# A change to a kernel

A Trainium2 kernel in raw Bass. Each change is traced through the code before it is run; then its result is given, and at the end why.

## The inputs

From the reference program:

~~~python
kernel_name = 'mk_metaformer_d1_conv_nchw256_r4_142b62'
_drawn_inputs = setup_inputs
def setup_inputs(seed: int=0):
    np.random.seed(seed)
    _w = jnp.asarray
    def _rec_inputs():
        import jax
        import jax.numpy as jnp
        _gk = jax.random.key(seed)
        x = -0.0003929 + 0.9999 * jax.random.normal(jax.random.fold_in(_gk, 1), (16, 64, 32, 32), jnp.float32)
        return x
    x = _rec_inputs()
    def _L0_conv_setup():
        import jax, jax.numpy as jnp
        import numpy as np
        from jax import lax
        DN = ('NCHW', 'OHWI', 'NCHW')
        key = jax.random.key(seed)
        k1, k2 = jax.random.split(key)
        N, C_IN, H, W, C_OUT, K = (16, 64, 32, 32, 64, 3)
        x = jax.random.normal(k1, (N, C_IN, H, W), dtype=jnp.float32)
        stdv = 1.0 / np.sqrt(C_IN * K * K)
        weight = jax.random.uniform(k2, (C_OUT, K, K, C_IN), dtype=jnp.float32, minval=-stdv, maxval=stdv)
        return {'x': x, 'weight': weight}
    _L0_conv_all = _L0_conv_setup()
    _L0_conv_in = {k: v for k, v in _L0_conv_all.items() if k in ('weight',)}
    del _L0_conv_all
    def _L0_ffn_setup():
        import math
        import jax, jax.numpy as jnp
        import numpy as np
        CAPACITY_FACTOR = 1.25
        TOP_K = 2
        LN_EPS = 1e-05
        def _layer_norm(x, gamma, beta):
            mu = jnp.mean(x, axis=-1, keepdims=True)
            var = jnp.var(x, axis=-1, keepdims=True)
            return (x - mu) * jax.lax.rsqrt(var + LN_EPS) * gamma + beta
        key = jax.random.key(seed)
        ks = jax.random.split(key, 4)
        B, S, D, F, E = (8, 1024, 64, 128, 8)
        x = jax.random.normal(ks[0], (B, S, D), dtype=jnp.float32)
        Wr = jax.random.normal(ks[1], (D, E), dtype=jnp.float32) / np.sqrt(D)
        br = jnp.zeros((E,), jnp.float32)
        W1 = jax.random.normal(ks[2], (E, D, F), dtype=jnp.float32) / np.sqrt(D)
        b1 = jnp.zeros((E, F), jnp.float32)
        W2 = jax.random.normal(ks[3], (E, F, D), dtype=jnp.float32) / np.sqrt(F)
        b2 = jnp.zeros((E, D), jnp.float32)
        gamma = jnp.ones((D,), jnp.float32)
        beta = jnp.zeros((D,), jnp.float32)
        return {'x': x, 'Wr': Wr, 'br': br, 'W1': W1, 'b1': b1, 'W2': W2, 'b2': b2, 'gamma': gamma, 'beta': beta}
    _L0_ffn_all = _L0_ffn_setup()
    _L0_ffn_in = {k: v for k, v in _L0_ffn_all.items() if k in ('Wr', 'br', 'W1', 'b1', 'W2', 'b2', 'gamma', 'beta')}
    del _L0_ffn_all
    return {'x': x, 'L0_conv_weight': _L0_conv_in['weight'], 'L0_ffn_Wr': _L0_ffn_in['Wr'], 'L0_ffn_br': _L0_ffn_in['br'], 'L0_ffn_W1': _L0_ffn_in['W1'], 'L0_ffn_b1': _L0_ffn_in['b1'], 'L0_ffn_W2': _L0_ffn_in['W2'], 'L0_ffn_b2': _L0_ffn_in['b2'], 'L0_ffn_gamma': _L0_ffn_in['gamma'], 'L0_ffn_beta': _L0_ffn_in['beta']}
def setup_inputs(seed=0):
    import zlib
    import numpy as np
    out = dict(_drawn_inputs(seed))
    spreads = {'L0_ffn_br': (0.0, 0.1),
     'L0_ffn_b1': (0.0, 0.8),
     'L0_ffn_b2': (0.0, 0.8),
     'L0_ffn_gamma': (1.0, 0.6),
     'L0_ffn_beta': (0.0, 0.8)}
    factors = {'L0_ffn_Wr': 8.0}
    for name, (base, spread) in spreads.items():
        noise = np.random.default_rng([zlib.crc32(name.encode()), seed]).standard_normal(out[name].shape)
        drawn = base * np.exp(spread * noise) if base else spread * noise
        out[name] = jnp.asarray(drawn.astype(out[name].dtype))
    for name, factor in factors.items():
        out[name] = (out[name] * factor).astype(out[name].dtype)
    return out
~~~

## The kernel

This version passes the check below. Parts that the changes do not touch are left out, as marked.

~~~python
from contextlib import ExitStack
import numpy as np
import concourse.bass as bass
from concourse import mybir
N_IMG, CH, H, W = 16, 64, 32, 32
TOK = H * W
PAIRS = N_IMG // 2
EXPERTS, FFN = 8, 128
HALF = TOK // 2
ROWS_HALF = H // 2
PW = W + 2
PADDED = (H + 2) * PW
REGIONS = 2 * PADDED
QUARTER = TOK // 4
EPS_LN = 1e-5
CAPACITY = float(-(-N_IMG * TOK * 5 // (4 * EXPERTS)))
RSTD_SCALE = 128.0
W1_SCALE = 64.0
C_CENTER, C_SUM, C_IOTA8, C_PART, C_EYE, C_ONES = 0, 128, 160, 168, 169, 185
C_LOAD = C_ONES + 128
C32 = C_LOAD + 16
C_NEGMEAN, C_SPREAD, C_ID16 = 0, 128, 640
C16 = C_ID16 + 64
GROUP = [(0, 1), (2, 3), (4, 5), (6, 7)]
GROUPS = len(GROUP)
SQ_SLOTS = 3
GROUP += [(PAIRS + p,) for p in range(PAIRS)]
GROUP_OF = {n: g for g, members in enumerate(GROUP) for n in members}
VAR_AT = {2: 0, 4: 1}
SPREAD_AT = {3: (0, 1), 5: (2,), 6: (3,)}
EARLY = 4
FILL_START, FILL_CONV, FILL_SPREAD, FILL_UP, FILL_LAST = 7, 4, 17, (3, 6, 3), (6, 18)
MAGIC = float(0x5F3759DF)
ZERO_OF = [0, 1, 1, 1, 2, 2, 2, 2]
def constants():
    c = np.zeros((128, C32), np.float32)
    for b in (0, 64):
        c[b:b + 64, C_CENTER + b:C_CENTER + b + 64] = np.eye(64) - 1.0 / CH
        c[b:b + 64, C_SUM + b // 64] = 1.0 / CH
    c[:, C_IOTA8:C_IOTA8 + 8] = np.arange(8) - 8
    c[:, C_PART] = np.arange(128)
    c[0:16, C_EYE:C_EYE + 16] = np.eye(16)
    c[:, C_ONES:C_ONES + 128] = 1.0
    c[:, C_LOAD:C_LOAD + 16] = TOK / CAPACITY
    d = np.zeros((128, C16), np.float16)
    for b in (0, 64):
        d[b:b + 64, C_NEGMEAN + b:C_NEGMEAN + b + 64] = -1.0 / CH
    for j in range(4):
        for b in (0, 1):
            for part in (0, 2):
                d[32 * j + part + b, C_SPREAD + 128 * j + 64 * b:C_SPREAD + 128 * j + 64 * b + 64] = 1 / RSTD_SCALE
    d[0:64, C_ID16:C_ID16 + 64] = np.eye(64)
    return c, d
def metaformer(nc, x, conv_w, Wr, br, W1, b1, W2, b2, gamma, beta, const32, const16, out):
    F32, F16, I32, F8 = mybir.dt.float32, mybir.dt.float16, mybir.dt.int32, mybir.dt.float8e4
    ALU, ACT, AX = mybir.AluOpType, mybir.ActivationFunctionType, mybir.AxisListType
    LO, HI = slice(0, 64), slice(64, 128)
    IMG = (LO, HI)
    x_pairs = x.rearrange("(q b) c h w -> q (b c) (h w)", b=2)
    out_pairs = out.rearrange("(q b) c h w -> q (b c) (h w)", b=2)
    with ExitStack() as ctx:
        def sb(name, shape, dt=F32):
            return ctx.enter_context(nc.sbuf_tensor(name, shape, dt))
        def sem(name):
            return ctx.enter_context(nc.semaphore(name))
        xs = sb("xs", [128, PAIRS, TOK])
        us = sb("us", [128, PAIRS, TOK])
        conv16 = sb("conv16", [128, PAIRS, TOK], F16)
        split = sb("split", [128, PAIRS, 2, TOK], F16)
        signs = sb("signs", [128, PAIRS, REGIONS], F8)
        stack = sb("stack", [128, 3, 2, REGIONS], F8)
        zeros = sb("zeros", [128, HALF], F16)
        edge = sb("edge", [128, PADDED], F16)
        uh = sb("uh", [128, 2, TOK], F16)
        ul = sb("ul", [128, 2, TOK], F16)
        sq = sb("sq", [128, SQ_SLOTS, TOK])
        hid = signs[:].rearrange("q p n -> q (p n)").bitcast(F32)[:, 0:4 * TOK]\
            .rearrange("q (k b n) -> q k b n", k=2, b=2)
        var_t = sb("var_t", [128, HALF])
        stat = sb("stat", [128, 4, 16, 2])
        rstd_s = sb("rstd_s", [128, 16, 32], F16)
        rstd_t = sb("rstd_t", [128, 2, HALF], F16)
        c32 = sb("c32", [128, C32])
        c16 = sb("c16", [128, C16], F16)
        cw = sb("cw", [64, 3, 3, 64])
        cws = sb("cws", [64, 3, 3, 64], F16)
# ... lines 87 to 109 left out
        top8 = sb("top8", [N_IMG, 8])
        top8_at = sb("top8_at", [N_IMG, 8], mybir.dt.uint32)
        top_shifted = sb("top_shifted", [N_IMG, 2])
        top_exp = sb("top_exp", [N_IMG, 2])
        diag = sb("diag", [N_IMG, 2, 2, N_IMG])
        picks = sb("picks", [128, 2, N_IMG])
        offs = sb("offs", [1, 2, 32], I32)
        hot = sb("hot", [EXPERTS, 32])
        wden = sb("wden", [EXPERTS, 2, N_IMG])
        b1sel = sb("b1sel", [128, 32])
        b2sel = sb("b2sel", [128, PAIRS])
        ps = ctx.enter_context(nc.psum_tensor("ps", [128, 8, 512], F32))
        cen_ps = [(ps[:, b, :], ps[:, c, :]) for b, c in ((0, 1), (5, 6), (0, 1), (4, 7)) + ((0, 1),) * (PAIRS - 4)]
        conv_ps = [ps[:, b:b + 2, :] for b in (2,) * (PAIRS - 1) + (0,)]
        var_ps = ps[:, 4, :]
        spread_ps = [ps[:, b:b + 2, :] for b in (5,) * (PAIRS - 3) + (2, 5, 2)]
        misc_ps = ps[:, 7, :]
        picks_ps = (ps[:, 5, 0:32], ps[:, 6, 0:32])
        b1_ps = ps[:, 4, 0:32]
        b2_ps = ps[:, 7, 112:112 + PAIRS]
        hid_ps = (ps[:, 0:2, :], ps[:, 2:4, :])
        y_ps = ps[:, 5:7, :]
        def out_spread_ps(p, h):
            return ps[:, 7, :] if p < PAIRS - 2 else ps[:, 2 * (PAIRS - 1 - p) + h, :]
        s_x0 = [sem(f"x_half_loaded{h}") for h in range(2)]
        s_x = [sem(f"x_loaded{p}") for p in range(PAIRS)]
        s_c32 = sem("const32_loaded")
        s_c16c = sem("const16_loaded")
        s_cw = sem("conv_weights_loaded")
        s_w1 = sem("w1_loaded")
        s_w2 = sem("w2_loaded")
# ... lines 141 to 153 left out
        s_sign = sem("signs_done")
        s_keep = sem("centred_kept")
        s_edge = sem("edge_products")
        s_prod0 = sem("first_products_done")
        s_prod = sem("products_done")
        s_stack = [sem(f"stacked{b}") for b in range(3)]
        s_conv = sem("conv_done")
        s_c16 = sem("conv16_done")
        s_cc = sem("conv_centred")
        s_xc = sem("residual_centred")
        s_sq = sem("squares_done")
# ... lines 165 to 172 left out
        s_sp = sem("rstd_spread")
        s_u = sem("tokens_done")
        s_uh = sem("token_high")
        s_ul = sem("token_low")
        s_split = [sem(f"token_split{p}") for p in range(PAIRS)]
        s_ublk = sem("token_sums")
        s_route_pe = sem("route_products")
        s_route = {n: sem(n) for n in (
            "logits", "shift1", "weights1", "relief", "scaled", "shift2", "shift3", "top", "inverse",
            "diagonals", "offsets", "picks", "hot", "dense", "biases")}
        s_route_act = sem("route_scalar_steps")
        s_res = sem("residual_done")
# ... lines 185 to 196 left out
        def padded(ap):
            return ap.rearrange("q (r c) -> q r c", c=PW)
        @block.sync
        def _(sp):
            for h in range(2):
                at = slice(h * HALF, (h + 1) * HALF)
                sp.dma_start(xs[:, 0, at], x_pairs[0][:, at]).then_inc(s_x0[h], 16)
            for p in range(1, 4):
                sp.dma_start(xs[:, p, :], x_pairs[p]).then_inc(s_x[p], 16)
            def load_weights(p):
                if p == 1:
                    for b in range(2):
                        sp.dma_start(w1f[IMG[b], :, :], W1.rearrange("e d f -> d e f")).then_inc(s_w1, 16)
                elif p == 2:
                    sp.dma_start(w2f[:], W2.rearrange("e f d -> f e d")).then_inc(s_w2, 16)
                    sp.dma_start(b2f[:], b2).then_inc(s_w2, 16)
                elif p == 3:
                    sp.dma_start(b1f[:], b1).then_inc(s_w, 16)
                    sp.dma_start(brs[:], br.rearrange("(o e) -> o e", o=1).broadcast_to([N_IMG, EXPERTS]))\
                        .then_inc(s_w, 16)
                elif p in (4, 5):
                    b = IMG[p - 4]
                    sp.dma_start(wr[b, :], Wr).then_inc(s_w, 16)
                    sp.dma_start(gam[b, :], gamma.rearrange("(d o) -> d o", o=1)).then_inc(s_w, 16)
                    sp.dma_start(bet[b, :], beta.rearrange("(d o) -> d o", o=1)).then_inc(s_w, 16)
            def stack_signs(p, b):
                shifted = signs[IMG[b], p, 1:PADDED].rearrange("q (o n) -> q o n", o=1)\
                    .broadcast_to([64, 2, PADDED - 1])
                dst = stack[IMG[1 - b], p % 3, b, :].rearrange("q (o n) -> q o n", o=2)[:, :, 0:PADDED - 1]
                sp.dma_start(dst, shifted).then_inc(s_stack[p % 3], 16)
            def stack_own(p, b, regions):
                at = slice(PADDED * regions[0], PADDED * (regions[-1] + 1))
                sp.dma_start(stack[IMG[b], p % 3, b, at], signs[IMG[b], p, at]).then_inc(s_stack[p % 3], 16)
# ... lines 230 to 245 left out
            def split_pair(p):
                sp.wait_ge(s_ul, p + 1)
                for b in range(2):
                    sp.dma_start(split[IMG[b], p, b, :], uh[IMG[b], p % 2, :]).then_inc(s_split[p], 16)
                    sp.dma_start(split[IMG[1 - b], p, b, :], ul[IMG[b], p % 2, :]).then_inc(s_split[p], 16)
# ... lines 251 to 265 left out
            for h in range(2):
                at = slice(h * HALF, (h + 1) * HALF)
                if h == 0:
                    sp.wait_ge(s_o_pool, 3)
# ... lines 270 to 272 left out
            sp.wait_ge(s_out, 16 * (PAIRS + 1))
        @block.tensor
        def _(pe):
            def centre(p, h):
                if p == 0:
                    pe.wait_ge(s_x0[h], 16)
                elif h == 0:
                    pe.wait_ge(s_x[p], 16)
                if p == 0 and h == 0:
                    pe.wait_ge(s_c32, 16)
                if p == 3 and h == 1:
                    pe.wait_ge(s_cw_done, 1)
                elif h == 0 and p in (2, 4):
                    pe.wait_ge(s_keep, p - 1)
                elif h == 0 and p > 4:
                    pe.wait_ge(s_keep, p)
                nc.tensor.matmul(cen_ps[p][h], c32[:, C_CENTER:C_CENTER + 128],
                                 xs[:, p, h * HALF:(h + 1) * HALF], start=True, stop=True).then_inc(s_cen, 1)
            def turn_conv_weights():
                pe.wait_ge(s_cw_ord, 6)
                pe.wait_ge(s_c16c, 16)
                tr = misc_ps[:, 0:384].bitcast(F16).rearrange("q (n o) -> q n o", o=64)
                n = 0
                for b in range(2):
                    for r in range(3):
                        for h in range(2):
                            mm = nc.tensor.transpose(tr[:, n, :], cwo[:, b, r, h, :, :].rearrange("o t i -> o (t i)"),
                                                     c16[0:64, C_ID16:C_ID16 + 64])
                            n += 1
                mm.then_inc(s_cw_tr, 1)
            def convolve(p, halves=(0, 1)):
                if 0 in halves:
                    pe.wait_ge(s_stack[p % 3], 64 * (p // 3 + 1) + (32 if p % 3 == 0 else 0))
                if p == 0:
                    pe.wait_ge(s_cw_done, 1)
                for h in halves:
                    if 1 <= p < PAIRS - 1:
                        pe.wait_ge(s_xc, 2 * (p - 1) + h + 1)
                    elif p == PAIRS - 1:
                        pe.wait_ge(s_keep, PAIRS)
                    for r in range(3):
                        for t in range(2):
                            for b in range(2):
                                rows = padded(stack[:, p % 3, b, t * PADDED:(t + 1) * PADDED])
                                at = ROWS_HALF * h + r
                                mm = nc.tensor.matmul(conv_ps[p][IMG[b], h, :], cwT[:, b, r, t, :],
                                                      rows[:, at:at + ROWS_HALF, t:t + W],
                                                      start=(r == 0 and t == 0), stop=(r == 2 and t == 1),
                                                      skip_group_check=True)
                    mm.then_inc(s_conv, 1)
            def centre_conv(p):
                for h in range(2):
                    pe.wait_ge(s_c16, 2 * p + h + 1)
                    mm = nc.tensor.matmul(conv_ps[p][:, h, :], c16[:, C_NEGMEAN:C_NEGMEAN + 128],
                                          conv16[:, p, h * HALF:(h + 1) * HALF], start=False, stop=True,
                                          skip_group_check=True)
                    mm.then_inc(s_cc, 1)
            def variances(g):
                pairs = len(GROUP[g])
                pe.wait_ge(s_sq, GROUP[g][-1] + 1 + (g == len(GROUP) - 1))
                if g == 0:
                    pe.wait_ge(s_keep, 4)
                else:
                    pe.wait_ge(s_vt, g)
                run = pairs * QUARTER
                for j in range(4):
                    at = j * run % TOK
                    runs = sq[:, GROUP[g][j * run // TOK] % SQ_SLOTS, at:at + run]
                    mm = nc.tensor.matmul(var_ps[32 * j:32 * j + 32, 0:run], c32[:, C_SUM:C_SUM + 32],
                                          runs, start=True, stop=True)
                mm.then_inc(s_var, 1)
            def spread(p):
                g = GROUP_OF[p]
                if p == GROUP[g][0]:
                    pe.wait_ge(s_rt, g + 1)
                if p == 0:
                    pe.wait_ge(s_keep, 2)
                elif p < PAIRS - 3:
                    pe.wait_ge(s_u, p)
                elif p == PAIRS - 3:
                    pe.wait_ge(s_xc, 2 * (PAIRS - 1))
                else:
                    pe.wait_ge(s_u, p - 1)
                for h in range(2):
                    if len(GROUP[g]) == 1:
                        for j in range(2):
                            q = 2 * h + j
                            mm = nc.tensor.matmul(spread_ps[p][:, h, j * QUARTER:(j + 1) * QUARTER],
                                                  c16[:, C_SPREAD + 128 * q:C_SPREAD + 128 * (q + 1)],
                                                  rstd_t[:, g % 2, 0:QUARTER], start=True, stop=True)
                    else:
                        q = 2 * (p - GROUP[g][0]) + h
                        mm = nc.tensor.matmul(spread_ps[p][:, h, :],
                                              c16[:, C_SPREAD + 128 * q:C_SPREAD + 128 * (q + 1)],
                                              rstd_t[:, g % 2, :], start=True, stop=True)
                mm.then_inc(s_sp, 1)
            def fill(n, bank=4):
                for i in range(n):
                    nc.tensor.matmul(ps[:, bank, :], zeros[:, 0:128], zeros[:], start=True, stop=True)
            pe.wait_ge(s_zero_v, 1)
            fill(FILL_START)
            for p in range(4):
                for h in range(2):
                    centre(p, h)
                if p == 0:
                    turn_conv_weights()
            fill(FILL_CONV, 2)
            for p in range(PAIRS - 1):
                convolve(p, (0,))
                if p == 6:
                    variances(2)
                convolve(p, (1,))
                if p + 4 < PAIRS:
                    centre(p + 4, 0)
                centre_conv(p)
                if p + 4 < PAIRS:
                    centre(p + 4, 1)
                for q in SPREAD_AT.get(p, ()):
                    spread(q)
                if p in VAR_AT:
                    variances(VAR_AT[p])
            convolve(PAIRS - 1)
            centre_conv(PAIRS - 1)
            spread(4)
            spread(5)
            variances(GROUPS - 1)
            fill(FILL_SPREAD, 0)
            spread(6)
            spread(7)
            pe.wait_ge(s_ublk, 3)
            pe.wait_ge(s_w, 16 * 8)
            nc.tensor.matmul(misc_ps[0:N_IMG, 0:8], ublk[:].rearrange("q b n -> q (b n)"), wr[:],
                             start=True, stop=True).then_inc(s_route_pe, 1)
            fill(FILL_UP[0], 0)
            pe.wait_ge(s_route["weights1"], 1)
            nc.tensor.matmul(misc_ps[0:N_IMG, 8:16], c32[0:N_IMG, C_LOAD:C_LOAD + N_IMG], weight[:, 0, :],
                             start=True, stop=True).then_inc(s_route_pe, 1)
            fill(FILL_UP[1], 0)
            for i in (1, 0):
                pe.wait_ge(s_route["diagonals"], 2 - i)
                nc.tensor.matmul(picks_ps[i], c32[0:N_IMG, C_ONES:C_ONES + 128],
                                 diag[:, i, :, :].rearrange("q k n -> q (k n)"), start=True,
                                 stop=True).then_inc(s_route_pe, 1)
            fill(FILL_UP[2], 0)
            def chosen_b1():
                pe.wait_ge(s_route["hot"], 1)
                nc.tensor.matmul(b1_ps, b1f[:], hot[:], start=True, stop=True).then_inc(s_route_pe, 1)
            def chosen_b2():
                pe.wait_ge(s_route["dense"], 2)
                for b in range(2):
                    mm = nc.tensor.matmul(b2_ps[IMG[b], :], b2f[:], wden[:, 0, b * PAIRS:(b + 1) * PAIRS],
                                          start=True, stop=True)
                mm.then_inc(s_route_pe, 1)
            def up(p, k, b):
                u = 2 * (2 * p + k) + b
                e = pe.value_load(offs[0:1, 0, k * 16 + b * PAIRS + p:k * 16 + b * PAIRS + p + 1],
                                  min_val=0, max_val=(EXPERTS - 1) * 2 * FFN)
                if k == 0:
                    pe.wait_ge(s_split[p], 64)
                if u >= 2:
                    pe.wait_ge(s_gelu, u - 1)
                table = w1s[:].rearrange("q e s f -> q (e s f)")
                for h in range(2):
                    for part in range(2):
                        mm = nc.tensor.matmul(hid_ps[b][:, h, :], table[:, bass.ds(e + part * FFN, FFN)],
                                              split[:, p, b, h * HALF:(h + 1) * HALF],
                                              start=(part == 0), stop=(part == 1))
                mm.then_inc(s_up, 1)
            def down(p, k, halves=(0, 1)):
                if 0 in halves:
                    pe.wait_ge(s_gelu, 2 * (2 * p + k) + 2)
                    pe.wait_ge(s_w2s, 4 * p + 2 * k + 2)
                    if k == 0 and p >= 1:
                        pe.wait_ge(s_z, p)
                for h in halves:
                    for b in range(2):
                        mm = nc.tensor.matmul(y_ps[IMG[b], h, :], w2sel[:, k, b, p, :],
                                              hid[:, k, b, h * HALF:(h + 1) * HALF],
                                              start=(k == 0), stop=(k == 1), skip_group_check=True)
                    mm.then_inc(s_down, 1)
            def spread_out(p, h):
                if h == 0:
                    pe.wait_ge(s_rt, GROUPS + p + 1)
                if p == 0 and h == 0:
                    pe.wait_ge(s_route["biases"], 2)
                if 1 <= p + h and p < PAIRS - 2:
                    pe.wait_ge(s_zr, 2 * p + h)
                to = out_spread_ps(p, h)
                for j in range(2):
                    q = 2 * h + j
                    mm = nc.tensor.matmul(to[:, j * QUARTER:(j + 1) * QUARTER],
                                          c16[:, C_SPREAD + 128 * q:C_SPREAD + 128 * (q + 1)],
                                          rstd_t[:, (GROUPS + p) % 2, 0:QUARTER],
                                          start=True, stop=True)
                mm.then_inc(s_sp2, 1)
            pe.wait_ge(s_w1l, 1)
            pe.wait_ge(s_route["offsets"], 1)
            last = PAIRS - 1
            for p in range(PAIRS):
                up(p, 0, 0)
                if p == 0:
                    chosen_b1()
                up(p, 0, 1)
                if p == 0:
                    chosen_b2()
                if p >= 1:
                    down(p - 1, 1)
                up(p, 1, 0)
                if p >= 2:
                    spread_out(p - 2, 0)
                up(p, 1, 1)
                if p >= 2:
                    spread_out(p - 2, 1)
                if p < last:
                    down(p, 0)
                if 1 <= p < last:
                    variances(GROUPS + p - 1)
            down(last, 0, (0,))
            variances(GROUPS + last - 1)
            down(last, 0, (1,))
            down(last, 1)
            fill(FILL_LAST[0], 0)
            variances(GROUPS + last)
            for h in range(2):
                spread_out(last - 1, h)
            fill(FILL_LAST[1], 0)
            for h in range(2):
                spread_out(last, h)
        @block.scalar
        def _(act):
            act.dma_start(c32[:], const32).then_inc(s_c32, 16)
            act.dma_start(cw[:], conv_w).then_inc(s_cw, 16)
            act.dma_start(c16[:], const16).then_inc(s_c16c, 16)
            act.wait_ge(s_cw, 16)
            nc.scalar.activation(cws[:], cw[:], ACT.Sign).then_inc(s_cw_sign, 1)
            def centred_parts(p):
                if p != 3:
                    at = (0, 1) if p != 1 else (5, 6)
                    return [(slice(0, H), slice(0, TOK), ps[:, at[0]:at[1] + 1, :].rearrange("q h n -> q (h n)"))]
                return [(slice(h * ROWS_HALF, (h + 1) * ROWS_HALF), slice(h * HALF, (h + 1) * HALF), cen_ps[p][h])
                        for h in range(2)]
            def signs_of(p):
                act.wait_ge(s_zero, 1 + ZERO_OF[p])
                grid = padded(signs[:, p, 0:PADDED])[:, 1:1 + H, 1:1 + W]
                if p == 0:
                    for h in range(2):
                        act.wait_ge(s_cen, h + 1)
                        nc.scalar.activation(grid[:, h * ROWS_HALF:(h + 1) * ROWS_HALF, :],
                                             cen_ps[p][h].rearrange("q (r c) -> q r c", c=W), ACT.Sign,
                                             saturate=False).then_inc(s_sign0, 1)
                else:
                    act.wait_ge(s_cen, 2 * p + 2)
                    for rows, cols, centred in centred_parts(p):
                        sign = nc.scalar.activation(grid[:, rows, :], centred.rearrange("q (r c) -> q r c", c=W),
                                                    ACT.Sign, saturate=False)
                    sign.then_inc(s_sign, 1)
                for rows, cols, centred in centred_parts(p):
                    keep = nc.scalar.activation(us[:, p, cols], centred, ACT.Copy)
                keep.then_inc(s_keep, 1)
            def keep_conv(p, halves=(0, 1)):
                for h in halves:
                    act.wait_ge(s_conv, 2 * p + h + 1)
                    nc.scalar.activation(conv16[:, p, h * HALF:(h + 1) * HALF], conv_ps[p][:, h, :],
                                         ACT.Copy).then_inc(s_c16, 1)
            def square(n, h=None):
                if n < PAIRS:
                    act.wait_ge(s_xc, 2 * n + 2)
                else:
                    act.wait_ge(s_z, n - PAIRS + (h or 0) + 1)
                if n >= SQ_SLOTS and not h:
                    act.wait_ge(s_var, GROUP_OF[n - SQ_SLOTS] + 1)
                at = slice(0, TOK) if h is None else slice(h * HALF, (h + 1) * HALF)
                nc.scalar.activation(sq[:, n % SQ_SLOTS, at], us[:, n % PAIRS, at], ACT.Square).then_inc(s_sq, 1)
            def token_high(p):
                act.wait_ge(s_u, p + 1)
                if p >= 2:
                    act.wait_ge(s_split[p - 2], 64)
                nc.scalar.activation(uh[:, p % 2, :], us[:, p, :], ACT.Copy).then_inc(s_uh, 1)
            for p in range(4):
                signs_of(p)
            for p in range(PAIRS - 1):
# ... lines 554 to 558 left out
                if p == 1:
                    act.wait_ge(s_w1, 32)
                    nc.scalar.activation(w1s[:, :, 0, :], w1f[:], ACT.Copy, scale=W1_SCALE).then_inc(s_w1h, 1)
                elif p in (4, 5):
                    token_high(p - 4)
            keep_conv(PAIRS - 1)
# ... lines 565 to 568 left out
            for n, (source, result, shift) in enumerate(((logit[:, 0, :], expo[:, 0, :], neg_top[:, 0:1]),
                                                         (logit[:, 1, :], expo[:, 1, :], neg_top[:, 1:2]),
                                                         (top_shifted[:], top_exp[:], 0.0))):
                act.wait_ge(s_route[f"shift{n + 1}"], 1)
                nc.scalar.activation(result, source, ACT.Exp, bias=shift,
                                     accum_out=total[:, n:n + 1]).then_inc(s_route_act, 1)
            nc.scalar.activation(warm[:], c32[:, C_ONES:C_ONES + 1], ACT.Gelu)
            def gelu(p, k, b):
                u = 2 * (2 * p + k) + b
                act.wait_ge(s_up, u + 1)
                if u == 0:
                    act.wait_ge(s_route["biases"], 1)
                if p >= 1:
                    act.wait_ge(s_down, 4 * (p - 1) + 2 * k + 2)
                col = k * 16 + b * PAIRS + p
                nc.scalar.activation(hid[:, k, b, :], hid_ps[b].rearrange("q h n -> q (h n)"), ACT.Gelu,
                                     bias=b1sel[:, col:col + 1], scale=1 / W1_SCALE).then_inc(s_gelu, 1)
            for p in range(PAIRS):
                gelu(p, 0, 0)
# ... lines 588 to 600 left out
        def _(pool):
# ... lines 602 to 606 left out
            def product(p):
                if p >= 3:
                    pool.wait_ge(s_sign, p)
                    pool.wait_ge(s_prod, p - 1)
                    nc.gpsimd.tensor_tensor(out=edge[:, 1:PADDED - 1], in0=signs[:, p, 0:PADDED - 2],
                                            in1=signs[:, p, 2:PADDED], op=ALU.mult).then_inc(s_edge, 1)
                pool.wait_ge(s_edge, p + 1)
                nc.gpsimd.tensor_tensor(out=signs[:, p, PADDED + 1:2 * PADDED - 1], in0=edge[:, 1:PADDED - 1],
                                        in1=signs[:, p, 1:PADDED - 1], op=ALU.mult, saturate=False).then_inc(s_prod, 1)
            def token_low(p):
                pool.wait_ge(s_uh, p + 1)
                nc.gpsimd.tensor_tensor(out=ul[:, p % 2, :], in0=us[:, p, :], in1=uh[:, p % 2, :],
                                        op=ALU.subtract).then_inc(s_ul, 1)
# ... lines 620 to 627 left out
            def select_w2(p):
                for k in range(2):
                    for b in range(2):
                        col = k * 16 + b * PAIRS + p
                        e = pool.value_load(offs[0:1, 1, col:col + 1], min_val=0, max_val=(EXPERTS - 1) * CH)
                        nc.gpsimd.tensor_tensor(out=w2sel[:, k, b, p, :], in0=table[:, bass.ds(e, CH)],
                                                in1=picks[:, k, b * PAIRS + p:b * PAIRS + p + 1].broadcast_to([128, CH]),
                                                op=ALU.mult).then_inc(s_w2s, 1)
            pool.wait_ge(s_route["offsets"], 2)
            pool.wait_ge(s_route["picks"], 1)
            pool.wait_ge(s_w2c, 4)
            select_w2(0)
# ... lines 640 to 646 left out
            def output(p, at=slice(0, TOK), half=2):
                pool.wait_ge(s_zr, 2 * p + half)
                pool.wait_ge(s_beta, p - (PAIRS - 3) + 1)
                nc.gpsimd.tensor_tensor(out=xs[:, p, at], in0=us[:, p, at], in1=xs[:, p, at],
                                        op=ALU.add).then_inc(s_o_pool, 1)
# ... lines 652 to 655 left out
        def _(dve):
# ... lines 657 to 659 left out
            def edges(p):
                if p == 0:
                    dve.wait_ge(s_sign0, 2)
                else:
                    dve.wait_ge(s_sign, p)
                if p == 1:
                    dve.wait_ge(s_prod0, 1)
                elif p >= 2:
                    dve.wait_ge(s_prod, p - 1)
                nc.vector.tensor_tensor(out=edge[:, 1:PADDED - 1], in0=signs[:, p, 0:PADDED - 2],
                                        in1=signs[:, p, 2:PADDED], op=ALU.mult).then_inc(s_edge, 1)
# ... lines 671 to 699 left out
            def step(i):
                steps[0] += 1
                i.then_inc(s_newton, 1)
                dve.wait_ge(s_newton, steps[0])
            def views(g):
                return (stat[:, i, 0:8 * len(GROUP[g]), :] for i in range(4))
# ... lines 706 to 719 left out
            def refine(g):
# ... lines 721 to 731 left out
                if 2 <= g <= GROUPS + 1:
                    dve.wait_ge(s_sp, GROUP[g - 2][-1] + 1)
                elif g > GROUPS + 1:
                    dve.wait_ge(s_sp2, 2 * (g - 1 - GROUPS))
                V.transpose(rstd_t[:, g % 2, 0:32 * n],
                            rstd_s[:, 0:n, :].rearrange("q a c -> q (a c)")).then_inc(s_rt, 1)
            def inverse_deviations(g):
                estimate(g)
                refine(g)
            def residual(p):
                for h in range(2):
                    half = us[:, p, h * HALF:(h + 1) * HALF]
                    dve.wait_ge(s_cc, 2 * p + h + 1)
                    nc.vector.tensor_tensor(out=half, in0=half, in1=conv_ps[p][:, h, :], op=ALU.add).then_inc(s_xc, 1)
            def tokens(p):
                dve.wait_ge(s_sp, p + 1)
                nc.vector.scalar_tensor_tensor(out=us[:, p, :], in0=us[:, p, :], scalar=1.0,
                                               in1=spread_ps[p].rearrange("q h n -> q (h n)"), op0=ALU.mult, op1=ALU.mult,
                                               accum_out=usum[:, p:p + 1]).then_inc(s_u, 1)
            order_conv_weights()
            edges(0)
            dve.wait_ge(s_edge, 1)
            nc.vector.tensor_tensor(out=signs[:, 0, PADDED + 1:2 * PADDED - 1], in0=edge[:, 1:PADDED - 1],
                                    in1=signs[:, 0, 1:PADDED - 1], op=ALU.mult, saturate=False).then_inc(s_prod0, 1)
            dve.wait_ge(s_cw_tr, 1)
            nc.vector.tensor_copy(cwT[:].rearrange("q b r t o -> q (b r t o)"),
                                  misc_ps[:, 0:384].bitcast(F16)).then_inc(s_cw_done, 1)
            for p in range(1, 3):
                edges(p)
            for p in range(PAIRS):
                if p == PAIRS - 2:
                    inverse_deviations(2)
                residual(p)
                for q in SPREAD_AT.get(p, ()):
                    tokens(q)
                if p in VAR_AT and p < PAIRS - 2:
                    inverse_deviations(VAR_AT[p])
                if p == 1:
                    expert_weights()
            tokens(4)
            tokens(5)
            inverse_deviations(GROUPS - 1)
            tokens(6)
            tokens(7)
            dve.wait_ge(s_u, PAIRS)
            dve.wait_ge(s_ublk, 1)
            nc.vector.tensor_copy(ublk[LO, 0, :], usum[LO, :]).then_inc(s_ublk, 1)
            nc.vector.tensor_copy(ublk[HI, 1, :], usum[HI, :]).then_inc(s_ublk, 1)
            V = nc.vector
            def then(name, i, value=1):
                i.then_inc(s_route[name], 1)
                dve.wait_ge(s_route[name], value)
            dve.wait_ge(s_route_pe, 1)
            then("logits", V.scalar_tensor_tensor(out=logit[:, 0, :], in0=misc_ps[0:16, 0:8], scalar=1.0 / TOK,
                                                  in1=brs[:], op0=ALU.mult, op1=ALU.add))
            V.tensor_reduce(neg_top[:, 0:1], logit[:, 0, :], AX.X, ALU.max, negate=True).then_inc(s_route["shift1"], 1)
            dve.wait_ge(s_route_act, 1)
            then("inverse", V.reciprocal(inverse[:, 0:1], total[:, 0:1]), 1)
            V.tensor_scalar(weight[:, 0, :], expo[:, 0, :], inverse[:, 0:1], None,
                            ALU.mult).then_inc(s_route["weights1"], 1)
            dve.wait_ge(s_route_pe, 2)
            then("relief", V.reciprocal(relief[:], misc_ps[0:16, 8:16]))
            then("scaled", V.scalar_tensor_tensor(out=logit[:, 1, :], in0=relief[:], scalar=1.0, in1=weight[:, 0, :],
                                                  op0=ALU.min, op1=ALU.mult))
            V.tensor_reduce(neg_top[:, 1:2], logit[:, 1, :], AX.X, ALU.max, negate=True).then_inc(s_route["shift2"], 1)
            dve.wait_ge(s_route_act, 2)
            V.max(top8[:], expo[:, 1, :]).then_inc(s_route["top"], 1)
            V.reciprocal(inverse[:, 1:2], total[:, 1:2]).then_inc(s_route["inverse"], 1)
            dve.wait_ge(s_route["top"], 1)
            V.max_index(top8_at[:], top8[:], expo[:, 1, :]).then_inc(s_route["top"], 1)
            dve.wait_ge(s_route["inverse"], 2)
            V.tensor_scalar(top_shifted[:], top8[:, 0:2], top8[:, 0:1], inverse[:, 1:2], ALU.subtract,
                            ALU.mult).then_inc(s_route["shift3"], 1)
            dve.wait_ge(s_route["top"], 2)
            eye = c32[0:16, C_EYE:C_EYE + 16].rearrange("q (o n) -> q o n", o=1).broadcast_to([16, 2, 16])
            V.tensor_tensor(out=diag[:, 1, :, :], in0=eye,
                            in1=top8_at[:, 0:2].rearrange("q (k o) -> q k o", o=1).broadcast_to([16, 2, 16]),
                            op=ALU.mult).then_inc(s_route["diagonals"], 1)
            dve.wait_ge(s_route_act, 3)
            then("inverse", V.reciprocal(inverse[:, 2:3], total[:, 2:3]), 3)
            V.scalar_tensor_tensor(out=diag[:, 0, :, :], in0=eye, scalar=inverse[:, 2:3],
                                   in1=top_exp[:].rearrange("q (k o) -> q k o", o=1).broadcast_to([16, 2, 16]),
                                   op0=ALU.mult, op1=ALU.mult).then_inc(s_route["diagonals"], 1)
            dve.wait_ge(s_route_pe, 3)
            V.tensor_scalar(offs[0:1, 0, :], picks_ps[1][0:1, :], float(2 * FFN), None,
                            ALU.mult).then_inc(s_route["offsets"], 1)
            V.tensor_scalar(hot[:], picks_ps[1][0:8, :], c32[0:8, C_PART:C_PART + 1], None,
                            ALU.is_equal).then_inc(s_route["hot"], 1)
            V.tensor_scalar(offs[0:1, 1, :], picks_ps[1][0:1, :], float(CH), None,
                            ALU.mult).then_inc(s_route["offsets"], 1)
            dve.wait_ge(s_route_pe, 4)
            then("picks", V.tensor_copy(picks[:].rearrange("q k n -> q (k n)"), picks_ps[0]))
            dve.wait_ge(s_route["hot"], 1)
            then("dense", V.tensor_tensor(out=wden[:].rearrange("q k n -> q (k n)"), in0=hot[:],
                                          in1=picks[0:8, :, :].rearrange("q k n -> q (k n)"), op=ALU.mult))
            then("dense", V.tensor_tensor(out=wden[:, 0, :], in0=wden[:, 0, :], in1=wden[:, 1, :], op=ALU.add), 2)
            dve.wait_ge(s_route_pe, 5)
            V.tensor_copy(b1sel[:], b1_ps).then_inc(s_route["biases"], 1)
            dve.wait_ge(s_route_pe, 6)
            then("biases", V.tensor_copy(b2sel[:], b2_ps), 2)
            def mixture(p, h=None):
                at = slice(0, TOK) if h is None else slice(h * HALF, (h + 1) * HALF)
                dve.wait_ge(s_down, 4 * p + 4 - (h == 0))
                nc.vector.scalar_tensor_tensor(out=us[:, p, at], in0=y_ps.rearrange("q h n -> q (h n)")[:, at],
                                               scalar=b2sel[:, p:p + 1], in1=us[:, p, at],
                                               op0=ALU.add, op1=ALU.add).then_inc(s_z, 1)
            def normalise(p, h):
                dve.wait_ge(s_sp2, 2 * p + h + 1)
                half = us[:, p, h * HALF:(h + 1) * HALF]
                spread = out_spread_ps(p, h)
                nc.vector.scalar_tensor_tensor(out=half, in0=half, scalar=gam[:], in1=spread,
                                               op0=ALU.mult, op1=ALU.mult).then_inc(s_zr, 1)
            def output(p, h=None):
                at = slice(0, TOK) if h is None else slice(h * HALF, (h + 1) * HALF)
                dve.wait_ge(s_zr, 2 * p + 2 - (h == 0))
                dve.wait_ge(s_res, p + 1)
                if p < PAIRS - 3:
                    nc.vector.scalar_tensor_tensor(out=xs[:, p, at], in0=us[:, p, at], scalar=bet[:],
                                                   in1=xs[:, p, at], op0=ALU.add, op1=ALU.add).then_inc(s_o, 1)
                else:
                    dve.wait_ge(s_beta, p - (PAIRS - 3) + 1)
                    nc.vector.tensor_tensor(out=xs[:, p, at], in0=us[:, p, at], in1=xs[:, p, at],
                                            op=ALU.add).then_inc(s_o, 1)
# ... lines 855 to 876 left out
_INS = ["x", "L0_conv_weight", "L0_ffn_Wr", "L0_ffn_br", "L0_ffn_W1", "L0_ffn_b1", "L0_ffn_W2", "L0_ffn_b2",
        "L0_ffn_gamma", "L0_ffn_beta"]
def kernel(**inputs):
    import concourse.bacc as _bacc
    from concourse import mybir as _mybir
    from concourse.bass_utils import run_bass_kernel_spmd as _run
    nc = _bacc.Bacc("TRN2", target_bir_lowering=False, num_devices=1)
    arrays, args = {}, []
    c32, c16 = constants()
    for name, a in [(n, np.ascontiguousarray(inputs[n])) for n in _INS] + [("const32", c32), ("const16", c16)]:
        arrays[f"in_{name}"] = a
        args.append(nc.dram_tensor(f"in_{name}", a.shape, _mybir.dt.from_np(a.dtype), kind="ExternalInput").ap())
    args.append(nc.dram_tensor("out_0", (N_IMG, CH, H, W), _mybir.dt.float32, kind="ExternalOutput").ap())
# ... lines 890 to 892 left out
~~~

## The check

Each version is built for the chip and then run in the instruction-level simulator with its race detector on. The run must end, and the outputs must be finite and agree with the reference within bounds. A version can fail by a data race, a semaphore race, a deadlock, NaN or inf, wrong values, a read of memory that it has not written, or a refusal by the build. The simulator fills memory that was never written with NaN and refuses most reads of bytes that still belong to an earlier tile. The race detector takes semaphore waits and drains, with what follows from them, as order. Queue order serves between TensorE's matmuls and transposes, except in the row-tile case below; on another engine it does not order a compute instruction's write after an earlier compute instruction's read, whatever the distance. It also counts as data races, when nothing orders them, two engines on one PSUM bank and 32-partition quadrant, reads included; two matmuls from different row tiles of one tiling mode into one bank and quadrant; and two Pool instructions in which different Q7 cores both read or both write the same 16 partitions, the cores being counted from each operand's start partition. A wait on an engine's compute instruction covers its earlier compute instructions. Most reads of SBUF or PSUM bytes last written under another tensor's name are refused, padding included.

## Change 1, to the kernel above

~~~diff
--- before.py
+++ after.py
@@ -27,7 +27,7 @@
 GROUP += [(PAIRS + p,) for p in range(PAIRS)]
 GROUP_OF = {n: g for g, members in enumerate(GROUP) for n in members}
 VAR_AT = {2: 0, 4: 1}
-SPREAD_AT = {3: (0, 1), 5: (2,), 6: (3,)}
+SPREAD_AT = {3: (0, 1), 5: (2, 3)}
 EARLY = 4
 FILL_START, FILL_CONV, FILL_SPREAD, FILL_UP, FILL_LAST = 7, 4, 17, (3, 6, 3), (6, 18)
 MAGIC = float(0x5F3759DF)
@@ -122,7 +122,7 @@
         cen_ps = [(ps[:, b, :], ps[:, c, :]) for b, c in ((0, 1), (5, 6), (0, 1), (4, 7)) + ((0, 1),) * (PAIRS - 4)]
         conv_ps = [ps[:, b:b + 2, :] for b in (2,) * (PAIRS - 1) + (0,)]
         var_ps = ps[:, 4, :]
-        spread_ps = [ps[:, b:b + 2, :] for b in (5,) * (PAIRS - 3) + (2, 5, 2)]
+        spread_ps = [ps[:, b:b + 2, :] for b in (5, 5, 5, 0, 5, 2, 5, 2)]
         misc_ps = ps[:, 7, :]
         picks_ps = (ps[:, 5, 0:32], ps[:, 6, 0:32])
         b1_ps = ps[:, 4, 0:32]
@@ -309,7 +309,7 @@
                     if 1 <= p < PAIRS - 1:
                         pe.wait_ge(s_xc, 2 * (p - 1) + h + 1)
                     elif p == PAIRS - 1:
-                        pe.wait_ge(s_keep, PAIRS)
+                        pe.wait_ge(s_u, 4)
                     for r in range(3):
                         for t in range(2):
                             for b in range(2):
@@ -320,13 +320,11 @@
                                                       start=(r == 0 and t == 0), stop=(r == 2 and t == 1),
                                                       skip_group_check=True)
                     mm.then_inc(s_conv, 1)
-            def centre_conv(p):
-                for h in range(2):
-                    pe.wait_ge(s_c16, 2 * p + h + 1)
-                    mm = nc.tensor.matmul(conv_ps[p][:, h, :], c16[:, C_NEGMEAN:C_NEGMEAN + 128],
-                                          conv16[:, p, h * HALF:(h + 1) * HALF], start=False, stop=True,
-                                          skip_group_check=True)
-                    mm.then_inc(s_cc, 1)
+            def centre_conv(p, h):
+                pe.wait_ge(s_c16, 2 * p + h + 1)
+                nc.tensor.matmul(conv_ps[p][:, h, :], c16[:, C_NEGMEAN:C_NEGMEAN + 128],
+                                 conv16[:, p, h * HALF:(h + 1) * HALF], start=False, stop=True,
+                                 skip_group_check=True).then_inc(s_cc, 1)
             def variances(g):
                 pairs = len(GROUP[g])
                 pe.wait_ge(s_sq, GROUP[g][-1] + 1 + (g == len(GROUP) - 1))
@@ -347,12 +345,12 @@
                     pe.wait_ge(s_rt, g + 1)
                 if p == 0:
                     pe.wait_ge(s_keep, 2)
-                elif p < PAIRS - 3:
-                    pe.wait_ge(s_u, p)
-                elif p == PAIRS - 3:
+                elif p == 3:
+                    pe.wait_ge(s_keep, PAIRS)
+                elif p == 5:
                     pe.wait_ge(s_xc, 2 * (PAIRS - 1))
                 else:
-                    pe.wait_ge(s_u, p - 1)
+                    pe.wait_ge(s_u, (p + 1) // 2 * 2 - 1)
                 for h in range(2):
                     if len(GROUP[g]) == 1:
                         for j in range(2):
@@ -377,22 +375,29 @@
                 if p == 0:
                     turn_conv_weights()
             fill(FILL_CONV, 2)
-            for p in range(PAIRS - 1):
-                convolve(p, (0,))
-                if p == 6:
-                    variances(2)
-                convolve(p, (1,))
+            for p in range(PAIRS - 2):
+                convolve(p)
+                if p in SPREAD_AT:
+                    spread(SPREAD_AT[p][0])
                 if p + 4 < PAIRS:
                     centre(p + 4, 0)
-                centre_conv(p)
+                centre_conv(p, 0)
+                if p in SPREAD_AT:
+                    spread(SPREAD_AT[p][1])
+                centre_conv(p, 1)
                 if p + 4 < PAIRS:
                     centre(p + 4, 1)
-                for q in SPREAD_AT.get(p, ()):
-                    spread(q)
                 if p in VAR_AT:
                     variances(VAR_AT[p])
-            convolve(PAIRS - 1)
-            centre_conv(PAIRS - 1)
+            convolve(6, (0,))
+            variances(2)
+            convolve(6, (1,))
+            centre_conv(6, 0)
+            convolve(7, (0,))
+            centre_conv(6, 1)
+            convolve(7, (1,))
+            centre_conv(7, 0)
+            centre_conv(7, 1)
             spread(4)
             spread(5)
             variances(GROUPS - 1)
~~~

### Trace

1. The hunks in order.
 - `SPREAD_AT` moves `spread(3)`/`tokens(3)` from trip 6 to trip 5: `{3: (0, 1), 5: (2, 3)}`. Both TensorE and VectorE read this table.
 - `spread_ps` becomes banks (5,5,5,0,5,2,5,2). Only entry 3 differs from before, banks 5-6 to banks 0-1.
 - `convolve(7)` waits `s_u >= 4` in place of `s_keep >= 8`.
 - `centre_conv(p)` becomes `centre_conv(p, h)`, one matmul and one `s_cc` increment per call.
 - `spread`: p = 3 waits `s_keep >= 8`, p = 5 waits `s_xc >= 14`, other p > 0 wait `s_u >= (p + 1) // 2 * 2 - 1`.
 - The TensorE main loop covers p = 0..5, with spreads placed among the `centre_conv` halves. Trips 6 and 7 are written out.
 No hunk touches the VectorE, ScalarE, Pool or sync code.

2. The new wait values of `spread`. p = 1 gives 2 // 2 * 2 - 1 = 1. p = 2 gives 3 // 2 * 2 - 1 = 1. p = 4 gives 3, p = 6 gives 5, p = 7 gives 7. p = 0 keeps `s_keep >= 2`. `s_rt` is waited on only for the first member of a group: p = 0 (`s_rt >= 1`), 2 (`>= 2`), and 4 with its group number plus 1 (`>= 3`), and 6 (`>= 4`).

3. Is `s_u >= 1` too low for `spread(2)`, which overwrites banks 5-6 while `tokens(1)` may still read them? `spread(2)` also waits `s_rt >= 2`. That increment comes from the `V.transpose` at the end of `inverse_deviations(1)`, issued by VectorE in trip 4 after `tokens(1)` of trip 3. A wait on an engine's compute instruction covers its earlier compute instructions, so the read of banks 5-6 is ordered before the write.

4. `spread(3)` writes banks 0-1, last used by `centre(7, ·)` and read by ScalarE's `keep` copy for pair 7. Pair 7's keep raises `s_keep` to 8, and `pe.wait_ge(s_keep, PAIRS)` waits for it. `centre(7, 1)` is placed in trip 3, before trip 5. The next writer of banks 0-1 is `convolve(7)`, which waits `s_u >= 4`, that is `tokens(3)`, the reader. Ordered on both sides.

5. TensorE trips 0 to 2 by hand. Trip 0: `convolve(0)`, `centre(4, 0)` (`s_keep >= 3`), `centre_conv(0, 0)`, `centre_conv(0, 1)`, `centre(4, 1)`. No spread, since 0 is not in `SPREAD_AT`. The sequence matches the removed one, so `s_cc` reaches 2. Trip 1 gives `s_cc` = 4. Trip 2 gives 6, then `variances(0)` issues and `s_var` becomes 1. On VectorE, `residual(0)`, `residual(1)` and `residual(2)` take `s_cc` 1..6, then `inverse_deviations(0)` needs `s_var`. The body of `estimate` is left out; the printed tail of `refine` gives `s_rt` = 1.

6. TensorE trip 3, in issue order:
 - `convolve(3)`, waiting `s_xc >= 5` and `>= 6`, from `residual(2)`: met.
 - `spread(0)`, waiting `s_rt >= 1` and `s_keep >= 2`: met; `s_sp` = 1.
 - `centre(7, 0)`, waiting `s_keep >= 7`.
 - `centre_conv(3, 0)`, waiting `s_c16 >= 7`; `s_cc` = 7.
 - `spread(1)`, waiting `s_u >= 1`.
 - `centre_conv(3, 1)`, waiting `s_c16 >= 8`; it would bring `s_cc` to 8.
 - `centre(7, 1)`.
 The wait of `spread(1)` stands before the eighth `s_cc` increment on the same queue.

7. Who raises `s_u` to 1? The printed increment is in `tokens`: `accum_out=usum[:, p:p + 1]).then_inc(s_u, 1)`. Its eight calls match `dve.wait_ge(s_u, PAIRS)`, and ScalarE's `token_high(p)` waits `s_u >= p + 1`, so one increment per token pair is the scheme. The first call is `tokens(0)`, reached on VectorE through
 `residual(p)` and then `for q in SPREAD_AT.get(p, ()): tokens(q)` with p = 3.

8. VectorE trip 3. `residual(3)` runs h = 0 with `dve.wait_ge(s_cc, 7)`: met by `centre_conv(3, 0)`. Then h = 1 with `dve.wait_ge(s_cc, 2 * p + h + 1)` = 8. Only after that comes `tokens(0)`. So `tokens(0)` needs `s_cc` = 8.

9. Can `s_cc` reach 8 in another way? `s_cc` is incremented in `centre_conv` alone among the printed lines, once per half. By step 6 it stands at 7 while TensorE sits at `pe.wait_ge(s_u, 1)`. TensorE needs `tokens(0)`; VectorE, ahead of `tokens(0)`, needs `centre_conv(3, 1)`; that matmul is behind TensorE's wait. The Trainium skill's account of TensorE lets only weight loads be pulled ahead while matmuls stay in program order, and the wait stands in the instruction stream ahead of `centre_conv(3, 1)`. The cycle is closed and independent of timing.

10. Was this cycle absent before the change? Formerly `centre_conv(3)` issued both halves before the loop over `SPREAD_AT`, so `s_cc` = 8 preceded `spread(0)` and `spread(1)`. VectorE passed `residual(3)`, ran `tokens(0)`, and `s_u` = 1 released `spread(1)`. The split of `centre_conv` around the second spread is what puts the wait first.

11. Trip 5 has the same shape but a different wait: `spread(3)` sits between `centre_conv(5, 0)` and `centre_conv(5, 1)` and waits `s_keep >= 8`, with no `s_rt` term because 3 is not first in `(2, 3)`. ScalarE supplies that, not `tokens(2)`, so no VectorE step behind `residual(5)` is required. Moving its banks to 0-1 is what makes that placement free of a cycle. `spread(1)` keeps banks 5-6, shared with `spread(0)`, so it still has to wait for `tokens(0)`.

12. The remainder, briefly. `spread(4)` waits `s_u >= 3` for `tokens(2)`, the last reader of banks 5-6. `spread(5)` waits `s_xc >= 14`, the `residual(6)` read of banks 2-3. `spread(6)` waits `s_u >= 5` (`tokens(4)`), `spread(7)` waits `s_u >= 7`, past `tokens(5)`. `convolve(7, (0,))` between the halves of `centre_conv(6)` writes banks 0-1, disjoint from banks 2-3. The ScalarE ordering of `keep_conv` and `square` is partly left out. It cannot lift the cycle, since no ScalarE step is one of its links.

13. Weighing. Up to trip 3 the TensorE order is that of the passing version, so no new race is met earlier. The cycle of steps 6 to 9 holds on every schedule: TensorE at `spread(1)`, VectorE at `residual(3)` h = 1. The forecast is that the run stops there without ending, a deadlock.

Verdict before the run: it deadlocks (chance of passing: 3 in 100).

### Result

The version deadlocked.

~~~text
DeadlockException: Deadlock detected!
simulate(): machine quiescent with 29 timeline(s) still parked — deadlock:
  core 0 I-116: parked on SemWait { wait: SyncWait { sync_type: semaphore, id: 132, ant_name: Some("products_done"), wait_mode: sem_ge_imm, wait_value: Some(7), wait_reg: None }, receive_overhead_ns: 0 }
  core 0 I-1658: parked on SemWait { wait: SyncWait { sync_type: semaphore, id: 126, ant_name: Some("centred"), wait_mode: sem_ge_imm, wait_value: Some(16), wait_reg: None }, receive_overhead_ns: 8 }
  core 0 I-1876: parked on SemWait { wait: SyncWait { sync_type: semaphore, id: 128, ant_name: Some("signs_done"), wait_mode: sem_ge_imm, wait_value: Some(7), wait_reg: None }, receive_overhead_ns: 8 }
  core 0 I-2443: parked on SemWait { wait: SyncWait { sync_type: semaphore, id: 138, ant_name: Some("conv_centred"), wait_mode: sem_ge_imm, wait_value: Some(8), wait_reg: None }, receive_overhead_ns: 7 }
[cut]
~~~

## Trying a fix

Steps 6 to 9 found this fault: `conv_centred` parked at 8 is `residual(3)`, h = 1; the cut list may hold TensorE's wait. `spread(1)` must follow `centre_conv(3, 1)`; behind `centre(7, 1)` it regains its former place, while `spread(3)`, cleared in step 11, stays between the halves.

~~~diff
--- before.py
+++ after.py
@@ -383,9 +383,11 @@
                     centre(p + 4, 0)
                 centre_conv(p, 0)
-                if p in SPREAD_AT:
+                if p == 5:
                     spread(SPREAD_AT[p][1])
                 centre_conv(p, 1)
                 if p + 4 < PAIRS:
                     centre(p + 4, 1)
+                if p == 3:
+                    spread(SPREAD_AT[p][1])
                 if p in VAR_AT:
                     variances(VAR_AT[p])
~~~

`s_cc` reaches 8 before `spread(1)` waits, so `tokens(0)` can raise `s_u` to 1. No bank, count or wait value changes. The risk is what the deadlock hid: `spread(3)` needs `s_keep` at 8 in trip 5, and `convolve(7, (0,))` now precedes `centre_conv(6, 1)`. Left-out ScalarE and sync lines could make either a cycle, but `keep` 7 likely needs only `centre(7, 1)`, and the printed bank reuse is ordered. A pass is expected. Chance of passing: 88 in 100.

The patched version passed the check.

The pass confirms that moving `spread(1)` behind the second half of `centre_conv(3)` cures the cycle; the patched version was not run on a chip. It gives up that spread's place between the halves in trip 3; trip 5 keeps its own. Issuing `tokens(0)` on VectorE ahead of the second half of `residual(3)` is another place to mend. The forecast guessed at left-out lines, and "needs only `centre(7, 1)`" is false: `signs_of(7)` also waits `s_zero >= 3`.

## Why change 1 failed

The rule is from the code: two in-order streams deadlock when each one's wait needs an increment queued behind the other's wait. Before the change, both halves of `centre_conv(3)` were issued ahead of either spread, which protected these lines. The Trainium skill's TensorE page keeps matmuls in program order, so a chip would hang too (not run).

The trace in hindsight. The forecast was right. Step 9 decided it, on the order found in steps 6 to 8.

Step 12 misnames the reach of `convolve(7, (0,))`, which writes bank 0 alone; bank 1 is written by `convolve(7, (1,))`, and both are still disjoint from banks 2-3.

The failing run confirms that trip 3 is reached, so the hidden `estimate` in step 5 did not stop `s_rt`. The bank and wait readings of steps 3, 4, 11 and 12 lie past that stop. The patched version keeps those banks and waits and passed, so the check found no race or second cycle there. The trace named no second fault, and none showed.

To carry over. When a producer's two halves are split around another instruction on one queue, check whether that instruction's wait needs a consumer step which the other engine issues only after its own wait for the second half. Walk both queues together, with semaphore values, through the first trip that uses the new order.
